# A change to a kernel

A Trainium2 kernel in raw Bass. Each change is traced through the code before it is run; then its result is given, and at the end why.

## The inputs

From the reference program:

~~~python
kernel_name = 'mk_flamingo_gated_d1_seqx_r4_ea1c3d'
~~~

The reference program's inputs, by name, type and shape:

~~~text
x: float32 [8, 256, 512]
ctx_2048: float32 [8, 256, 512]
g_xattn: float32 [1]
g_ffn: float32 [1]
L0_ffn_w1: float32 [2048, 512]
L0_ffn_b1: float32 [2048]
L0_ffn_w2: float32 [512, 2048]
L0_ffn_b2: float32 [512]
~~~

## The kernel

This version passes the check below. Parts that the changes do not touch are left out, as marked.

~~~python
from contextlib import ExitStack
import concourse.bass as bass
from concourse import mybir
F32 = mybir.dt.float32
BF16 = mybir.dt.bfloat16
F16 = mybir.dt.float16
ACT = mybir.ActivationFunctionType
ALU = mybir.AluOpType
AX = mybir.AxisListType
P = 128
B, S, D = 8, 256, 512
H, HD = 16, 32
INNER = 2048
NT = S // P
NC = D // P
NI = INNER // P
NN = INNER // 512
PAIRS = H // 2
GROUPS = H // 4
CAUSAL = P + S
SCALE = float(HD) ** -0.5
PARTS = 3
STACKED = 16 * NT
HALF = H // 2
KEYS_AT = 2
WB = 4
K_TOP = 16.0
TINY = 1e-30
MASKED = -1.0e30
BIAS = 9
CREDIT = 1
EPS_LN = 1e-5
EPS_RMS = 1e-6
EPS_Q = 1e-5
QMAX = 127.0
ROUND16 = 1536.0
class Chain:
    def __init__(self, eng, sem):
        self.eng, self.sem, self.count = eng, sem, 0
    def mark(self, ins):
        self.count += 1
        ins.then_inc(self.sem, 1)
        return self.count
    def wait(self, value=None):
        self.eng.wait_ge(self.sem, self.count if value is None else value)
    def link(self, ins):
        self.mark(ins)
        self.wait()
def build(nc, x, ctxT, ctx, g_xattn, g_ffn, w1T, b1, w2T, b2, out):
    with ExitStack() as stack:
        def sb(name, shape, dt=F32):
            return stack.enter_context(nc.sbuf_tensor(name, shape, dt))
        def sem(name):
            return stack.enter_context(nc.semaphore(name))
        ident_f = sb("ident_f", [P, P])
        ident_b = sb("ident_b", [P, P], BF16)
# ... lines 57 to 79 left out
        exp_scale = [sb(f"exp_scale{i}", [P, 1]) for i in range(2)]
# ... lines 81 to 88 left out
        k_pow2 = sb("k_pow2", [P, 1])
# ... lines 90 to 111 left out
        dq_parts = sb("dq_parts", [P, NT, 3, 3], BF16)
# ... lines 113 to 134 left out
        ps_s = [stack.enter_context(nc.psum_tensor(f"ps_s{i}", [P, 2, 512], F32)) for i in range(2)]
        ps_q = [stack.enter_context(nc.psum_tensor(f"ps_q{i}", [P, 2, S], F32)) for i in range(2)]
        ps_f = [stack.enter_context(nc.psum_tensor(f"ps_f{i}", [P, 512], F32)) for i in range(2)]
# ... lines 138 to 140 left out
        def block(src, b):
            return src[:, :, :, b * HD:(b + 1) * HD]
        def blocks(src, t, which):
            return src[:, t].rearrange("p h (c e) -> p h c e", e=HD)[:, :, which, :]
        ps_o = ps_f[1][:, :].rearrange("p (t e) -> p t e", t=NT)
        dq_ps = ps_q[1][0:BIAS, 1, 0:P].bitcast(BF16).rearrange("p (t q) -> p t q", q=P)
# ... lines 147 to 182 left out
        max_ready = sem("max_ready")
        shifted_ready = sem("shifted_ready")
        exp_done = sem("exp_done")
        probs_ready = sem("probs_ready")
        pv_ready = sem("pv_ready")
        oT_ready = sem("oT_ready")
        o_ready = sem("o_ready")
        att_ready = sem("att_ready")
        mid_ready = sem("mid_ready")
        stats_y = sem("stats_y")
        gain_y_ready = sem("gain_y_ready")
        y_int_ready = sem("y_int_ready")
        dq_y_ready = sem("dq_y_ready")
        dq_h_ready = sem("dq_h_ready")
        lim_y_ready = sem("lim_y_ready")
        dq_split = sem("dq_split")
        bias_ready = sem("bias_ready")
        y_turned = sem("y_turned")
        yT_ready = sem("yT_ready")
        up_ready = sem("up_ready")
        gelu_done = sem("gelu_done")
        ssq_done = sem("ssq_done")
        amax_h_ready = sem("amax_h_ready")
        qs_h_ready = sem("qs_h_ready")
        h_first_ready = sem("h_first_ready")
        h_int_ready = sem("h_int_ready")
        w2_summed = sem("w2_summed")
        w2_part_ready = sem("w2_part_ready")
        h_moved = [[sem(f"h_moved{t}{half}") for half in range(2)] for t in range(NT)]
        down_ready = sem("down_ready")
        y_done = sem("y_done")
        dve_order = sem("dve_order")
        pool_order = sem("pool_order")
        engines = stack.enter_context(nc.Block())
        x_d = x.rearrange("b (t p) d -> b p t d", p=P)
        v_d = ctx.rearrange("b (t p) (h e) -> b p t h e", p=P, e=HD)
        out_d = out.rearrange("b (t p) d -> b t p d", p=P)
        w1_d = w1T.rearrange("(c p) n -> c p n", p=P)
        w2_d = w2T.rearrange("(c i p) n -> c p i n", p=P, i=4)
        last_attn = B - 1
        alone = B - 2
        def down_bank(f, t):
            return ps_s[f - alone][:, t, :] if f >= alone else ps_f[0][:, :]
        @engines.sync
        def _(sp):
            def load_x(n):
                if n >= 3:
                    sp.wait_ge(mid_ready, GROUPS * (n - 2))
                sp.dma_start(x_in[n % 3][:], x_d[n]).then_inc(x_loaded[n % 3], 16)
            def load_v(n):
                if n >= 2:
                    sp.wait_ge(v_ready, n - 1)
                    sp.wait_ge(kl_ready, NT * (n - 1))
                sp.dma_start(v_in[n % 2][:], v_d[n]).then_inc(v_loaded[n % 2], 16)
            def turn(stacked, src, t, half, done):
                heads = slice(HALF * half, HALF * half + HALF)
                sp.dma_start_transpose(stacked[:, heads, t * P:(t + 1) * P],
                                       src[:, t, heads, :].rearrange("p h e -> p (h e)")
                                       ).then_inc(done[half], 16)
            def turn_qk(n, half):
                if half == 0:
                    if n >= 2:
                        sp.wait_ge(shifted_ready, PAIRS * (n - 1))
                    for t in range(NT):
                        sp.wait_ge(ql_ready, NT * n + t + 1)
# ... lines 248 to 258 left out
            def place_b1():
                sp.wait_ge(bias_cleared, 2)
                sp.wait_ge(b1_split, 1)
                for row in range(BIAS):
                    sp.dma_start(b1_parts[row:row + 1, :], b1_cut[:, row // 3, :]).then_inc(b1_placed, 16)
            def move_h(f, t):
                if f == last_attn:
                    sp.wait_ge(down_ready, NT * alone + t + 1)
                for half in range(2):
                    sp.wait_ge((h_first_ready, h_int_ready)[half], NT * f + t + 1)
                    cols = slice(half * INNER // 2, (half + 1) * INNER // 2)
                    sp.dma_start_transpose(hT[t][:, 8 * half:8 * half + 8, :],
                                           h_int[t][:, cols]).then_inc(h_moved[t][half], 16)
            def store(f, t):
                sp.wait_ge(y_done, NT * f + t + 1)
                sp.dma_start(out_d[f, t], y_out[t][:]).then_inc(out_stored[t], 16)
            sp.sem_inc(out_stored[0], 16 * CREDIT)
# ... lines 276 to 324 left out
        def _(pool):
# ... lines 326 to 336 left out
            def norm1(n):
                pool.wait_ge(stats_q, n + 1)
                pool.tensor_tensor(rstd_q[:], var_q[:], minus_half[:], ALU.pow).then_inc(rstd_ready, 1)
# ... lines 340 to 353 left out
            def copy_v(n):
                pool.wait_ge(v_loaded[n % 2], 16 * (n // 2 + 1))
                if n == 0:
                    pool.wait_ge(consts_made, 6)
                    pool.wait_ge(tanh_done, 1)
                else:
                    pool.wait_ge(pv_ready, PAIRS * n)
                pool.tensor_scalar(v_aug[:, :, :, 0:HD], v_in[n % 2][:], tanhs[:, 0:1], 0.0,
                                   ALU.mult, ALU.add).then_inc(v_ready, 1)
            def rms_gain(f, t):
                at = slice(t, t + 1)
                pool.wait_ge(ssq_done, 2 * (NT * f + t + 1))
                order.link(pool.tensor_scalar(w_h[:, at], ssq[:, t, 0:1], ssq[:, t, 1:2],
                                              INNER * EPS_RMS, ALU.add, ALU.add))
                order.link(pool.tensor_tensor(gain_h[:, at], w_h[:, at], minus_half[:, 0:1], ALU.pow))
            def rms_limit(f, t):
                at = slice(t, t + 1)
                pool.wait_ge(amax_h_ready, 2 * (NT * f + t) + 1)
                order.link(pool.tensor_scalar(lim_h[:, at], amax_h[:, t, 0:1], gain_h[:, at], EPS_Q,
                                              ALU.mult, ALU.max))
                pool.wait_ge(amax_h_ready, 2 * (NT * f + t + 1))
                order.link(pool.tensor_scalar(lim_h[:, at], amax_h[:, t, 1:2], gain_h[:, at],
                                              lim_h[:, at], ALU.mult, ALU.max))
                order.link(pool.tensor_tensor(inv_h[:, at], lim_h[:, at], minus_one[:, 0:1], ALU.pow))
                order.link(pool.tensor_scalar(qs_h[:, at], inv_h[:, at], gain_h[:, at], QMAX,
                                              ALU.mult, ALU.mult))
                pool.sem_inc(qs_h_ready, 1)
            def rms_back(f, t):
                if f == 0:
                    pool.wait_ge(scales_made, 2)
                pool.tensor_scalar(dq_h[f % 2][:, t:t + 1], lim_h[:, t:t + 1], w_scale[:, 1:2], 0.0,
                                   ALU.mult, ALU.add).then_inc(dq_h_ready, 1)
            def round_h(f, t):
                cols = slice(INNER // 2, INNER)
                if f == last_attn:
                    pool.wait_ge(h_moved[t][1], 16 * f)
                pool.tensor_scalar(h_int[t][:, cols], h[t][:, cols], qs_h[:, t:t + 1], ROUND16,
                                   ALU.mult, ALU.add).then_inc(h_int_ready, 1)
            def gain_of_y(n):
                pool.wait_ge(stats_y, n + 1)
                pool.tensor_tensor(gain_y[:], w_y[:], minus_half[:], ALU.pow).then_inc(gain_y_ready, 1)
            def split_dq(n):
                pool.wait_ge(lim_y_ready, n + 1)
                if n == 0:
                    pool.wait_ge(scales_made, 1)
                else:
                    pool.wait_ge(y_turned, NT * n)
                order.link(pool.tensor_scalar(inv_dq[:], inv_y[:], inv_w[:], 0.0, ALU.mult, ALU.add))
                def thrice(v):
                    return v[:, :, None].to_broadcast((P, NT, 3))
                order.link(pool.tensor_scalar(dq_parts[:, :, :, 0], thrice(inv_dq), 1.0, 0.0,
                                              ALU.mult, ALU.add))
                order.link(pool.tensor_tensor(rest_dq[:], inv_dq[:], dq_parts[:, :, 0, 0], ALU.subtract))
                order.link(pool.tensor_scalar(dq_parts[:, :, :, 1], thrice(rest_dq), 1.0, 0.0,
                                              ALU.mult, ALU.add))
                pool.tensor_tensor(dq_parts[:, :, :, 2], thrice(rest_dq), dq_parts[:, :, :, 1],
                                   ALU.subtract).then_inc(dq_split, 1)
            def add_b2(f):
                if f == 0:
                    pool.wait_ge(b2_done, 1)
                pool.wait_ge(y_int_ready, NT * (f + 1))
                order.link(pool.tensor_tensor(x_mid[f % 3][:], x_mid[f % 3][:],
                                              b2_gated[:, None, :].to_broadcast((P, NT, D)),
                                              ALU.add))
            def mask_probs(n, p):
                pool.wait_ge(exp_done, PAIRS * n + p + 1)
                for j in range(2):
                    diag = pT[p % 4][:, j, :].rearrange("p (s q) -> p s q", q=P)[:, 0::2, :]
                    last = pool.affine_select(out=diag, in_=diag, pattern=[[0, 2], [1, P]],
                                              compare_op=ALU.is_ge, fill=0.0, base=0,
                                              channel_multiplier=-1)
                last.then_inc(probs_ready, 1)
            def add_residual(n, g):
                pool.wait_ge(att_ready, GROUPS * n + g + 1)
                if g == 0:
                    pool.wait_ge(x_loaded[n % 3], 16 * (n // 3 + 1))
                cols = slice(g * P, (g + 1) * P)
                pool.tensor_tensor(x_mid[n % 3][:, :, cols], x_in[n % 3][:, :, cols],
                                   att[:, :, cols], ALU.add).then_inc(mid_ready, 1)
# ... lines 433 to 511 left out
        def _(act):
            def load_weights(piece):
                at = piece % WB
                if piece >= WB:
                    act.wait_ge(w_signed, piece - WB + 1)
                    act.wait_ge(w_summed[at], piece // WB)
                src = w1_d[piece] if piece < 4 else w2_d[piece - 4]
                dst = stage[at]
                if piece >= 4:
                    dst = dst.rearrange("p (i n) -> p i n", i=4)
                act.dma_start(dst, src).then_inc(w_loaded[at], 16)
            def sign_weights(piece):
                at = piece % WB
                act.wait_ge(w_loaded[at], 16 * (piece // WB + 1))
                dst = w1_sign[:, piece, :] if piece < 4 else \
                    w2_sign[:, 4 * (piece - 4):4 * (piece - 3), :].rearrange("p i n -> p (i n)")
                act.activation(dst, stage[at], ACT.Sign).then_inc(w_signed, 1)
            def sum_weights(piece):
                at = piece % WB
                if piece:
                    act.wait_ge(w_summed[(piece - 1) % WB], (piece - 1) // WB + 1)
                act.activation(junk[:], stage[at], ACT.Abs,
                               accum_out=mag_part[:, piece // 4, piece % 4:piece % 4 + 1]
                               ).then_inc(w_summed[at], 1)
            def take_weights(piece):
                sign_weights(piece)
                sum_weights(piece)
# ... lines 539 to 544 left out
            def q_high(n):
                act.wait_ge(xn_ready, n + 1)
                if n >= 1:
                    for stacked in q_stacked[(n - 1) % 2]:
                        act.wait_ge(stacked, STACKED * ((n - 1) // 2 + 1))
                for t in range(NT):
                    act.activation(blocks(q_src, t, slice(0, 2)),
                                   xn[:, t].rearrange("p (h e) -> p h e", e=HD)[:, :, None, :]
                                   .to_broadcast((P, H, 2, HD)), ACT.Copy).then_inc(qh_ready, 1)
            def k_high(n):
                act.wait_ge(k_scale_ready, n + 1)
                if n >= 1:
                    for stacked in k_stacked[(n - 1) % 2]:
                        act.wait_ge(stacked, STACKED * ((n - 1) // 2 + 1))
                for t in range(NT):
                    act.activation(blocks(k_src, t, slice(0, 3, 2)),
                                   v_in[n % 2][:, t][:, :, None, :].to_broadcast((P, H, 2, HD)),
                                   ACT.Copy, scale=k_scale[:]).then_inc(kh_ready, 1)
            def turn_y(f, t):
                act.wait_ge(y_turned, NT * f + t + 1)
                act.activation(yT[:, :, t, :], ps_q[t][:, 0, :].bitcast(F16)
                               .rearrange("p (c q) -> p c q", q=P), ACT.Copy,
                               bias=-ROUND16).then_inc(yT_ready, 1)
            def copy_dq():
                act.activation(dq_partsT[0:BIAS], dq_ps, ACT.Copy).then_inc(bias_ready, 1)
            def copy_part():
                act.wait_ge(w2_summed, 1)
                act.activation(w2_part[:], ps_s[0][:, 0, :], ACT.Copy).then_inc(w2_part_ready, 1)
            def gelu(f, k):
                t, part = k // NN, k % NN
                act.wait_ge(up_ready, NT * NN * f + k + 1)
                if k == 0:
                    act.wait_ge(dq_y_ready, f + 1)
                if f == last_attn and part == 0:
                    act.wait_ge(h_first_ready, NT * alone + t + 1)
                    act.wait_ge(h_int_ready, NT * alone + t + 1)
                act.activation(h[t][:, part * 512:(part + 1) * 512], ps_f[k % 2][:, :], ACT.Gelu,
                               scale=dq_y[f % 2][:, t:t + 1]).then_inc(gelu_done, 1)
            def square(f, t, half):
                cols = slice(half * INNER // 2, (half + 1) * INNER // 2)
                act.wait_ge(gelu_done, NN * (NT * f + t) + NN // 2 * (half + 1))
                act.activation(junk[:, cols], h[t][:, cols], ACT.Square,
                               accum_out=ssq[:, t, half:half + 1]).then_inc(ssq_done, 1)
            def exp(n, p):
                act.wait_ge(shifted_ready, PAIRS * n + p + 1)
                if n or p >= 4:
                    act.wait_ge(pv_ready, PAIRS * n + p - 3)
                act.activation(pT[p % 4][:], ps_s[0][:, :, 0:CAUSAL], ACT.Exp,
                               scale=exp_scale[n % 2][:]).then_inc(exp_done, 1)
            def keep_oT(n, p):
                act.wait_ge(pv_ready, PAIRS * n + p + 1)
                if n or p >= 4:
                    act.wait_ge(o_ready, GROUPS * n + p // 2 - 1)
                act.activation(oT[p % 4][:], ps_q[p % 2][:, 0, :], ACT.Copy).then_inc(oT_ready, 1)
            q_high(0)
            k_high(0)
# ... lines 601 to 641 left out
            sign_weights(5)
            exp(1, 4)
            keep_oT(1, 2)
            exp(1, 5)
            keep_oT(1, 3)
            sum_weights(5)
            exp(1, 6)
            keep_oT(1, 4)
            q_high(3)
            exp(1, 7)
            keep_oT(1, 5)
            sign_weights(6)
            keep_oT(1, 6)
            keep_oT(1, 7)
            k_high(3)
            sign_weights(7)
            for n in range(2, B):
                f = n - 2
                turn_y(f, 0)
                turn_y(f, 1)
                copy_dq()
                gelu(f, 0)
                gelu(f, 1)
                gelu(f, 2)
                square(f, 0, 0)
                gelu(f, 3)
                square(f, 0, 1)
                gelu(f, 4)
                if f == 0:
                    copy_part()
                gelu(f, 5)
                gelu(f, 6)
                gelu(f, 7)
                exp(n, 0)
                square(f, 1, 0)
                exp(n, 1)
                exp(n, 2)
                keep_oT(n, 0)
                square(f, 1, 1)
                exp(n, 3)
                keep_oT(n, 1)
                exp(n, 4)
                keep_oT(n, 2)
                exp(n, 5)
                keep_oT(n, 3)
                exp(n, 6)
                keep_oT(n, 4)
                exp(n, 7)
                keep_oT(n, 5)
                if n + 2 < B:
                    q_high(n + 2)
                keep_oT(n, 6)
                if n + 2 < B:
                    k_high(n + 2)
                keep_oT(n, 7)
            turn_y(6, 0)
            turn_y(6, 1)
            copy_dq()
            gelu(6, 0)
            gelu(6, 1)
            gelu(6, 2)
            square(6, 0, 0)
            gelu(6, 3)
            square(6, 0, 1)
            gelu(6, 4)
            gelu(6, 5)
            gelu(6, 6)
            gelu(6, 7)
            square(6, 1, 0)
            square(6, 1, 1)
            turn_y(7, 0)
            turn_y(7, 1)
            copy_dq()
            gelu(7, 0)
            gelu(7, 1)
            gelu(7, 2)
            square(7, 0, 0)
            gelu(7, 3)
            square(7, 0, 1)
            gelu(7, 4)
            gelu(7, 5)
            gelu(7, 6)
            square(7, 1, 0)
            gelu(7, 7)
            square(7, 1, 1)
        @engines.tensor
        def _(pe):
            pe.wait_ge(consts_made, 5)
            def spread_k(n):
                pe.wait_ge(k_amax_ready, n + 1)
                pe.transpose(k_all_ps, k_amax[:, 0:1].to_broadcast((P, P)),
                             ident_f[:]).then_inc(k_spread, 1)
            def scores(n, p):
                if p % GROUPS == 0:
                    pe.wait_ge(q_stacked[n % 2][p // GROUPS], STACKED * (n // 2 + 1))
                    pe.wait_ge(k_stacked[n % 2][p // GROUPS], STACKED * (n // 2 + 1))
                if p:
                    pe.wait_ge(scores_used, PAIRS * n + p)
                elif n:
                    pe.wait_ge(max_ready, 2 * n - 1)
                if n + 1 < B and p == (KEYS_AT if n else 0):
                    spread_k(n + 1)
                rows = slice(0, PARTS * HD)
                for j in range(2):
                    s, q, k = ps_s[1][:, j, :], q_stack[n % 2][rows, 2 * p + j], \
                        k_stack[n % 2][rows, 2 * p + j]
                    pe.matmul(s[:, 0:P], q[:, 0:P], k[:, 0:P], start=True, stop=False,
                              skip_group_check=True)
                    pe.matmul(s[:, P:CAUSAL], q[:, P:S], k[:, 0:S], start=False, stop=False,
                              skip_group_check=True)
                    diag = s[:, 0:CAUSAL].rearrange("p (s k) -> p s k", k=P)[:, 0::2, :]
                    last = pe.matmul(diag, ident_b[:], mask[:, None, :].to_broadcast((P, 2, P)),
                                     start=False, stop=True, skip_group_check=True)
                last.then_inc(scores_ready, 1)
            def turn_max(n):
                pe.wait_ge(max_split, n + 1)
                for t in range(NT):
                    last = pe.transpose(maxT_ps[:, t * P:(t + 1) * P], max_hl[:, t, :], ident_h[:])
                last.then_inc(max_turned, 1)
            def shifted(n, p):
                if p == 0:
# ... lines 763 to 767 left out
                if p or n:
                    pe.wait_ge(exp_done, PAIRS * n + p)
                for j in range(2):
                    s, q, k = ps_s[0][:, j, :], q_stack[n % 2][:, 2 * p + j], \
                        k_stack[n % 2][:, 2 * p + j]
                    pe.matmul(s[:, 0:S], k[:, 0:P], q[:, 0:S], start=True, stop=True)
                    last = pe.matmul(s[:, S:CAUSAL], k[:, P:S], q[:, P:S], start=True, stop=True)
                last.then_inc(shifted_ready, 1)
            def times_v(n, p):
                pe.wait_ge(probs_ready, PAIRS * n + p + 1)
                if p == 0:
                    pe.wait_ge(v_ready, n + 1)
                if p == 1 and 1 <= n <= 2:
                    pe.wait_ge(scales_made, n)
                if p >= 2 or n:
                    pe.wait_ge(oT_ready, PAIRS * n + p - 1)
                for k, keys, queries in ((0, slice(0, S), slice(0, S)), (1, slice(S, CAUSAL), slice(P, S))):
                    for j in range(2):
                        last = pe.matmul(ps_q[p % 2][2 * HD * j:2 * HD * (j + 1), 0, queries],
                                         v_aug[:, k, 2 * p + j, :], pT[p % 4][:, j, keys],
                                         start=k == 0, stop=k == 1)
                last.then_inc(pv_ready, 1)
            def turn_back(n, p):
                g = p // 2
                pe.wait_ge(oT_ready, PAIRS * n + p + 1)
                if p % 2 == 0:
                    if g or n:
                        pe.wait_ge(att_ready, GROUPS * n + g)
                    if g == 0 and n >= 2:
                        pe.wait_ge(gelu_done, NT * NN * (n - 1))
                for t in range(NT):
                    last = pe.transpose(ps_o[:, t, (p % 2) * P:(p % 2) * P + P],
                                        oT[p % 4][:, t * P:(t + 1) * P], ident_f[:])
                if p % 2:
                    last.then_inc(o_ready, 1)
            def turn_y(f, t):
                pe.wait_ge(y_int_ready, NT * f + t + 1)
                if f == last_attn:
                    pe.wait_ge(bias_ready, f)
                    pe.wait_ge(y_done, NT * alone)
                else:
                    pe.wait_ge(oT_ready, PAIRS * (f + 2))
                view = ps_q[t][:, 0, :].bitcast(F16).rearrange("p (c q) -> p c q", q=P)
                for c in range(NC):
                    last = pe.transpose(view[:, c, :], y_int[:, t, c * P:(c + 1) * P], ident_h[:])
                if t == 1:
                    pe.wait_ge(dq_split, f + 1)
                    for tile in range(NT):
                        last = pe.transpose(dq_ps[:, tile, :],
                                            dq_parts[:, tile].rearrange("p a b -> p (a b)"), ident_b[:])
                last.then_inc(y_turned, 1)
            def up(f, k):
                t, part = k // NN, k % NN
                if k == 0:
                    pe.wait_ge(yT_ready, NT * f + 1)
                    pe.wait_ge(bias_ready, f + 1)
                    if f == last_attn:
                        pe.wait_ge(gelu_done, NT * NN * f - 1)
                    elif f:
                        pe.wait_ge(y_done, NT * f - 1)
                elif k == 1:
                    if f == last_attn:
                        pe.wait_ge(gelu_done, NT * NN * f)
                    else:
                        pe.wait_ge(att_ready, GROUPS * (f + 2))
                else:
                    pe.wait_ge(gelu_done, NT * NN * f + k - 1)
                cols = slice(part * 512, (part + 1) * 512)
                for c in range(NC):
                    pe.matmul(ps_f[k % 2][:, :], yT[:, c, t, :], w1_sign[:, c, cols],
                              start=c == 0, stop=False)
                pe.matmul(ps_f[k % 2][:, :], dq_partsT[:, t, :], b1_parts[:, cols],
                          start=False, stop=True).then_inc(up_ready, 1)
            def down(f, t, half):
                bank = down_bank(f, t)
                if half == 0:
                    if f >= alone:
                        pe.wait_ge(exp_done, PAIRS * B)
                        pe.wait_ge(scores_used, PAIRS * B)
                    else:
                        pe.wait_ge(gelu_done, NT * NN * (f + t) + 7)
                        pe.wait_ge(y_done, NT * f + t)
                    pe.matmul(bank, offset[:], w2_part[:], start=True, stop=False)
                pe.wait_ge(h_moved[t][half], 16 * (f + 1))
                for i in range(8 * half, 8 * half + 8):
                    last = pe.matmul(bank, hT[t][:, i, :], w2_sign[:, i, :],
                                     start=False, stop=i == NI - 1)
                if half == 1:
                    last.then_inc(down_ready, 1)
            def sum_w2():
                pe.wait_ge(w_signed, 8)
                pe.wait_ge(exp_done, PAIRS * 2)
                for i in range(NI):
                    last = pe.matmul(ps_s[0][:, 0, :], ident_h[:], w2_sign[:, i, :],
                                     start=i == 0, stop=i == NI - 1, skip_group_check=True)
                last.then_inc(w2_summed, 1)
            def total_mag(w):
                pe.wait_ge(mag_added, w + 1)
                pe.matmul(mag_ps[:, w:w + 1], ones_f[:], mag[:, w:w + 1], start=True,
                          stop=True).then_inc(mag_spread, 1)
            spread_k(0)
            scores(0, 0)
            scores(0, 1)
            scores(0, 2)
            scores(0, 3)
            scores(0, 4)
            scores(0, 5)
            scores(0, 6)
            scores(0, 7)
            turn_max(0)
            shifted(0, 0)
            shifted(0, 1)
            times_v(0, 0)
            shifted(0, 2)
            times_v(0, 1)
            shifted(0, 3)
            turn_back(0, 0)
# ... lines 885 to 928 left out
            shifted(1, 6)
            scores(2, 3)
            turn_back(1, 3)
            times_v(1, 5)
            shifted(1, 7)
            scores(2, 4)
            turn_back(1, 4)
            times_v(1, 6)
            turn_back(1, 5)
            times_v(1, 7)
            scores(2, 5)
            turn_back(1, 6)
            turn_back(1, 7)
            scores(2, 6)
            scores(2, 7)
            pe.wait_ge(b1_placed, 16 * BIAS)
            for n in range(2, B):
                f = n - 2
                turn_y(f, 0)
                turn_y(f, 1)
                up(f, 0)
                up(f, 1)
                turn_max(n)
                up(f, 2)
                if f == 0:
                    sum_w2()
                up(f, 3)
                up(f, 4)
                up(f, 5)
                up(f, 6)
                if f == 0:
                    total_mag(1)
                up(f, 7)
                shifted(n, 0)
                if f:
                    down(f - 1, 1, 0)
                if n + 1 < B:
# ... lines 966 to 989 left out
                times_v(n, 4)
                down(f, 0, 1)
                shifted(n, 6)
                turn_back(n, 3)
                times_v(n, 5)
                if n + 1 < B:
                    scores(n + 1, 5)
                shifted(n, 7)
                turn_back(n, 4)
                times_v(n, 6)
                if n + 1 < B:
                    scores(n + 1, 6)
                turn_back(n, 5)
                times_v(n, 7)
                if n + 1 < B:
                    scores(n + 1, 7)
                turn_back(n, 6)
                turn_back(n, 7)
            turn_y(6, 0)
            turn_y(6, 1)
            up(6, 0)
            up(6, 1)
            up(6, 2)
            up(6, 3)
            up(6, 4)
            up(6, 5)
            up(6, 6)
            down(5, 1, 0)
            up(6, 7)
            down(5, 1, 1)
            turn_y(7, 0)
            turn_y(7, 1)
            up(7, 0)
            up(7, 1)
            up(7, 2)
            up(7, 3)
            down(6, 0, 0)
            down(6, 0, 1)
            up(7, 4)
            up(7, 5)
            up(7, 6)
            up(7, 7)
            down(6, 1, 0)
            down(6, 1, 1)
            down(7, 0, 0)
            down(7, 0, 1)
            down(7, 1, 0)
            down(7, 1, 1)
        @engines.vector
        def _(dve):
            order = Chain(dve, dve_order)
            def stats1(n):
# ... lines 1042 to 1044 left out
                for t in range(NT):
                    order.mark(dve.bn_stats(bn_q[:, t, :], x_in[n % 3][:, t, :]))
                order.wait()
                if n:
                    dve.wait_ge(xn_ready, n)
                for t in range(NT):
                    order.mark(dve.bn_aggr(mv_q[:, t, :], bn_q[:, t, :]))
                order.wait()
                dve.tensor_scalar(var_q[:], mv_q[:, :, 1], EPS_LN, None, ALU.add).then_inc(stats_q, 1)
            def norm1(n):
                dve.wait_ge(rstd_ready, n + 1)
                if n:
                    dve.wait_ge(qh_ready, NT * n)
                    dve.wait_ge(ql_ready, NT * n)
                for t in range(NT):
                    last = dve.tensor_scalar(xn[:, t, :], x_in[n % 3][:, t, :], mv_q[:, t, 0:1],
                                             rstd_q[:, t:t + 1], ALU.subtract, ALU.mult)
                last.then_inc(xn_ready, 1)
            def q_low(n):
                for t in range(NT):
                    dve.wait_ge(qh_ready, NT * n + t + 1)
                    dve.tensor_tensor(q_src[:, t, :, 2 * HD:3 * HD],
                                      xn[:, t].rearrange("p (h e) -> p h e", e=HD),
                                      q_src[:, t, :, 0:HD], ALU.subtract).then_inc(ql_ready, 1)
            def k_largest(n):
                dve.wait_ge(v_loaded[n % 2], 16 * (n // 2 + 1))
                if n:
                    dve.wait_ge(k_spread, n)
                dve.tensor_reduce(k_amax[:], v_in[n % 2][:].rearrange("p t h e -> p (t h e)"), AX.X,
                                  ALU.max, apply_absolute_value=True).then_inc(k_amax_ready, 1)
            def k_largest_all(n):
                dve.wait_ge(k_spread, n + 1)
                if n:
                    dve.wait_ge(scores_ready, PAIRS * (n - 1) + (KEYS_AT if n > 1 else 0) + 1)
                dve.tensor_reduce(k_top[:], k_all_ps, AX.X, ALU.max).then_inc(k_top_ready, 1)
            def k_scales(n):
                dve.wait_ge(k_top_ready, n + 1)
                if n:
                    dve.wait_ge(kh_ready, NT * n)
                order.mark(dve.tensor_scalar(k_pow2[:], k_top[:], TINY, None, ALU.max))
                order.wait()
                bits = k_pow2[:].bitcast(mybir.dt.int32)
                order.mark(dve.tensor_scalar(bits, bits, 0x7F800000, None, ALU.bitwise_and))
                order.wait()
                order.mark(dve.reciprocal(k_scale[:], k_pow2[:]))
                order.wait()
                dve.tensor_scalar(k_scale[:], k_scale[:], K_TOP, None,
                                  ALU.mult).then_inc(k_scale_ready, 1)
            def scale_exp(n):
                dve.tensor_scalar(exp_scale[n % 2][:], k_pow2[:], SCALE / K_TOP, None, ALU.mult)
            def k_low(n):
                for t in range(NT):
                    dve.wait_ge(kh_ready, NT * n + t + 1)
                    dve.scalar_tensor_tensor(out=k_src[:, t, :, HD:2 * HD], in0=v_in[n % 2][:, t],
                                             scalar=k_scale[:], in1=k_src[:, t, :, 0:HD],
                                             op0=ALU.mult, op1=ALU.subtract).then_inc(kl_ready, 1)
            def row_max(n, *pairs):
                for p in pairs:
                    dve.wait_ge(scores_ready, PAIRS * n + p + 1)
                    if p == 0 and n:
                        dve.wait_ge(max_split, n)
                    dve.tensor_reduce(neg_max[:, :, 2 * p:2 * p + 2].rearrange("p s h -> p h s"),
                                      ps_s[1][:, :, 0:CAUSAL].rearrange("p h (s k) -> p h s k", k=P),
                                      AX.X, ALU.max, negate=True).then_inc(scores_used, 1)
            def split_max(n):
                dve.wait_ge(scores_used, PAIRS * (n + 1))
                order.mark(dve.tensor_tensor(neg_max[:, 1], neg_max[:, 1], neg_max[:, 2], ALU.min))
                order.wait()
                if n:
                    dve.wait_ge(max_turned, n)
                order.mark(dve.tensor_copy(max_hl[:, :, 0:H], neg_max[:, 0:NT]))
                order.wait()
                dve.tensor_tensor(max_hl[:, :, H:2 * H], neg_max[:, 0:NT], max_hl[:, :, 0:H],
                                  ALU.subtract).then_inc(max_split, 1)
            def spread_max(n):
                dve.wait_ge(max_turned, n + 1)
                order.mark(dve.tensor_copy(maxT[PARTS * HD:P, :], maxT_ps))
                order.wait()
                for heads in (slice(0, 4), slice(4, H)):
                    dve.tensor_copy(q_stack[n % 2][PARTS * HD:P, heads, :],
                                    maxT[PARTS * HD:P, None, :].to_broadcast((
                                        2 * H, heads.stop - heads.start, S))).then_inc(max_ready, 1)
            def scale_att(n, g):
                dve.wait_ge(o_ready, GROUPS * n + g + 1)
                order.mark(dve.reciprocal(inv_sum[:], o_group[:, :, :, HD]))
                order.wait()
                if n:
                    dve.wait_ge(mid_ready, GROUPS * (n - 1) + g + 1)
                dve.tensor_tensor(
                    att[:, :, g * P:(g + 1) * P].rearrange("p t (h e) -> p t h e", e=HD),
                    o_group[:, :, :, 0:HD], inv_sum[:, :, :, None].to_broadcast((P, NT, 4, HD)),
                    ALU.mult).then_inc(att_ready, 1)
            def y_stats(n):
                dve.wait_ge(mid_ready, GROUPS * (n + 1))
                for t in range(NT):
                    order.mark(dve.bn_stats(bn_y[:, t, :], x_mid[n % 3][:, t, :]))
                order.wait()
                for t in range(NT):
                    order.mark(dve.bn_aggr(mv_y[:, t, :], bn_y[:, t, :]))
                order.wait()
                if n:
                    dve.wait_ge(gain_y_ready, n)
                dve.tensor_scalar(w_y[:], mv_y[:, :, 1], D * (1 + EPS_RMS), D * EPS_RMS * EPS_LN,
                                  ALU.mult, ALU.add).then_inc(stats_y, 1)
            def y_centre(n):
                for t in range(NT):
                    order.mark(dve.tensor_scalar(xc[:, t, :], x_mid[n % 3][:, t, :], mv_y[:, t, 0:1],
                                                 None, ALU.subtract))
                order.wait()
                order.mark(dve.tensor_reduce(amax_y[:], xc[:], AX.X, ALU.max, apply_absolute_value=True))
            def y_limit(n):
                dve.wait_ge(gain_y_ready, n + 1)
                if n:
                    dve.wait_ge(dq_split, n)
                order.wait()
                for t in range(NT):
                    order.mark(dve.tensor_scalar(lim_y[:, t:t + 1], amax_y[:, t:t + 1],
                                                 gain_y[:, t:t + 1], EPS_Q, ALU.mult, ALU.max))
                order.wait()
                dve.reciprocal(inv_y[:], lim_y[:]).then_inc(lim_y_ready, 1)
            def scale_y(n):
                dve.wait_ge(lim_y_ready, n + 1)
                dve.tensor_scalar(dq_y[n % 2][:], lim_y[:], w_scale[:, 0:1], None,
                                  ALU.mult).then_inc(dq_y_ready, 1)
            def y_round(n):
                dve.wait_ge(lim_y_ready, n + 1)
                order.mark(dve.scalar_tensor_tensor(out=qs_y[:], in0=gain_y[:], scalar=QMAX,
                                                    in1=inv_y[:], op0=ALU.mult, op1=ALU.mult))
                order.wait()
                if n:
                    dve.wait_ge(y_turned, NT * n)
                for t in range(NT):
                    dve.tensor_scalar(y_int[:, t, :], xc[:, t, :], qs_y[:, t:t + 1], ROUND16,
                                      ALU.mult, ALU.add).then_inc(y_int_ready, 1)
            def largest_h(f, t, half):
                cols = slice(half * INNER // 2, (half + 1) * INNER // 2)
                dve.wait_ge(gelu_done, NN * (NT * f + t) + NN // 2 * (half + 1))
                dve.tensor_reduce(amax_h[:, t, half:half + 1], h[t][:, cols], AX.X, ALU.max,
                                  apply_absolute_value=True).then_inc(amax_h_ready, 1)
            def round_h(f, t):
                dve.wait_ge(qs_h_ready, NT * f + t + 1)
                if f == last_attn:
                    dve.wait_ge(h_moved[t][0], 16 * f)
                dve.tensor_scalar(h_int[t][:, 0:INNER // 2], h[t][:, 0:INNER // 2], qs_h[:, t:t + 1],
                                  ROUND16, ALU.mult, ALU.add).then_inc(h_first_ready, 1)
            def finish(f, t):
                dve.wait_ge(down_ready, NT * f + t + 1)
                dve.wait_ge(dq_h_ready, NT * f + t + 1)
                dve.wait_ge(out_stored[t], 16 * (f + CREDIT))
                dve.scalar_tensor_tensor(out=y_out[t][:], in0=down_bank(f, t),
                                         scalar=dq_h[f % 2][:, t:t + 1],
                                         in1=x_mid[f % 3][:, t, :], op0=ALU.mult,
                                         op1=ALU.add).then_inc(y_done, 1)
            def sum_weights(piece):
                at = piece % WB
                dve.wait_ge(w_loaded[at], 16 * (piece // WB + 1))
                dve.tensor_reduce(mag_part[:, piece // 4, piece % 4:piece % 4 + 1], stage[at],
                                  AX.X, ALU.add, apply_absolute_value=True
                                  ).then_inc(w_summed[at], 1)
            def add_weights(w):
                for summed in w_summed:
                    dve.wait_ge(summed, w + 1)
                dve.tensor_reduce(mag[:, w:w + 1], mag_part[:, w, :], AX.X, ALU.add).then_inc(mag_added, 1)
            def gate_b2():
                dve.wait_ge(tanh_done, 1)
                dve.tensor_scalar(b2_gated[:], b2_row[:], tanhs[:, 1:2], None,
                                  ALU.mult).then_inc(b2_done, 1)
            def weight_scale(w):
                at = slice(w, w + 1)
                dve.wait_ge(mag_spread, w + 1)
                order.mark(dve.tensor_scalar(w_scale[:, at], mag_ps[:, at], 1.0 / (INNER * D),
                                             1.0 / QMAX, ALU.mult, ALU.mult))
                order.wait()
                if w == 0:
                    order.mark(dve.tensor_scalar(w_scale[:, at], w_scale[:, at], TINY, None, ALU.max))
                    order.wait()
                    dve.reciprocal(inv_w[:], w_scale[:, at]).then_inc(scales_made, 1)
                else:
                    dve.tensor_scalar(w_scale[:, at], w_scale[:, at], tanhs[:, 1:2], None,
                                      ALU.mult).then_inc(scales_made, 1)
            def split_b1():
                dve.wait_ge(small_loaded, 64)
                order.mark(dve.tensor_copy(b1_cut[:, 0], b1_raw[:]))
                order.wait()
                order.mark(dve.tensor_tensor(b1_raw[:], b1_raw[:], b1_cut[:, 0], ALU.subtract))
                order.wait()
                order.mark(dve.tensor_copy(b1_cut[:, 1], b1_raw[:]))
                order.wait()
                dve.tensor_tensor(b1_cut[:, 2], b1_raw[:], b1_cut[:, 1], ALU.subtract).then_inc(b1_split, 1)
            stats1(0)
# ... lines 1235 to 1388 left out
def kernel(x, ctx_2048, g_xattn, g_ffn, L0_ffn_w1, L0_ffn_b1, L0_ffn_w2, L0_ffn_b2):
# ... lines 1390 to 1405 left out
    aps = [nc.dram_tensor(k, v.shape, mybir.dt.from_np(v.dtype), kind="ExternalInput").ap()
           for k, v in arrays.items()]
    out = nc.dram_tensor("out_y", (B, S, D), F32, kind="ExternalOutput").ap()
# ... lines 1409 to 1412 left out
~~~

## The check

Each version is built for the chip and then run in the instruction-level simulator with its race detector on. The run must end, and the outputs must be finite and agree with the reference within bounds. A version can fail by a data race, a semaphore race, a deadlock, NaN or inf, wrong values, a read of memory that it has not written, or a refusal by the build. The simulator fills memory that was never written with NaN and refuses most reads of bytes that still belong to an earlier tile.

## Change 1, to the kernel above

~~~diff
--- before.py
+++ after.py
@@ -198,6 +198,7 @@
         dq_split = sem("dq_split")
         bias_ready = sem("bias_ready")
         y_turned = sem("y_turned")
+        dq_turned = sem("dq_turned")
         yT_ready = sem("yT_ready")
         up_ready = sem("up_ready")
         gelu_done = sem("gelu_done")
@@ -397,7 +398,7 @@
                 if n == 0:
                     pool.wait_ge(scales_made, 1)
                 else:
-                    pool.wait_ge(y_turned, NT * n)
+                    pool.wait_ge(dq_turned, n)
                 order.link(pool.tensor_scalar(inv_dq[:], inv_y[:], inv_w[:], 0.0, ALU.mult, ALU.add))
                 def thrice(v):
                     return v[:, :, None].to_broadcast((P, NT, 3))
@@ -565,7 +566,8 @@
                 act.activation(yT[:, :, t, :], ps_q[t][:, 0, :].bitcast(F16)
                                .rearrange("p (c q) -> p c q", q=P), ACT.Copy,
                                bias=-ROUND16).then_inc(yT_ready, 1)
-            def copy_dq():
+            def copy_dq(f):
+                act.wait_ge(dq_turned, f + 1)
                 act.activation(dq_partsT[0:BIAS], dq_ps, ACT.Copy).then_inc(bias_ready, 1)
             def copy_part():
                 act.wait_ge(w2_summed, 1)
@@ -657,9 +659,9 @@
             sign_weights(7)
             for n in range(2, B):
                 f = n - 2
+                copy_dq(f)
                 turn_y(f, 0)
                 turn_y(f, 1)
-                copy_dq()
                 gelu(f, 0)
                 gelu(f, 1)
                 gelu(f, 2)
@@ -694,9 +696,9 @@
                 if n + 2 < B:
                     k_high(n + 2)
                 keep_oT(n, 7)
+            copy_dq(6)
             turn_y(6, 0)
             turn_y(6, 1)
-            copy_dq()
             gelu(6, 0)
             gelu(6, 1)
             gelu(6, 2)
@@ -709,9 +711,9 @@
             gelu(6, 7)
             square(6, 1, 0)
             square(6, 1, 1)
+            copy_dq(7)
             turn_y(7, 0)
             turn_y(7, 1)
-            copy_dq()
             gelu(7, 0)
             gelu(7, 1)
             gelu(7, 2)
@@ -800,21 +802,27 @@
                                         oT[p % 4][:, t * P:(t + 1) * P], ident_f[:])
                 if p % 2:
                     last.then_inc(o_ready, 1)
+            def turn_dq(f):
+                pe.wait_ge(dq_split, f + 1)
+                if f == last_attn:
+                    pe.wait_ge(yT_ready, NT * f)
+                else:
+                    pe.wait_ge(oT_ready, PAIRS * (f + 2))
+                for tile in range(NT):
+                    last = pe.transpose(dq_ps[:, tile, :],
+                                        dq_parts[:, tile].rearrange("p a b -> p (a b)"), ident_b[:])
+                last.then_inc(dq_turned, 1)
             def turn_y(f, t):
                 pe.wait_ge(y_int_ready, NT * f + t + 1)
                 if f == last_attn:
-                    pe.wait_ge(bias_ready, f)
-                    pe.wait_ge(y_done, NT * alone)
+                    pe.wait_ge(yT_ready, NT * (f - 1) + t + 1)
                 else:
-                    pe.wait_ge(oT_ready, PAIRS * (f + 2))
+                    pe.wait_ge(oT_ready, PAIRS * (f + 2) - 1 + t)
+                if t == 1:
+                    pe.wait_ge(bias_ready, f + 1)
                 view = ps_q[t][:, 0, :].bitcast(F16).rearrange("p (c q) -> p c q", q=P)
                 for c in range(NC):
                     last = pe.transpose(view[:, c, :], y_int[:, t, c * P:(c + 1) * P], ident_h[:])
-                if t == 1:
-                    pe.wait_ge(dq_split, f + 1)
-                    for tile in range(NT):
-                        last = pe.transpose(dq_ps[:, tile, :],
-                                            dq_parts[:, tile].rearrange("p a b -> p (a b)"), ident_b[:])
                 last.then_inc(y_turned, 1)
             def up(f, k):
                 t, part = k // NN, k % NN
@@ -832,6 +840,8 @@
                         pe.wait_ge(att_ready, GROUPS * (f + 2))
                 else:
                     pe.wait_ge(gelu_done, NT * NN * f + k - 1)
+                if k == NN:
+                    pe.wait_ge(yT_ready, NT * f + 2)
                 cols = slice(part * 512, (part + 1) * 512)
                 for c in range(NC):
                     pe.matmul(ps_f[k % 2][:, :], yT[:, c, t, :], w1_sign[:, c, cols],
@@ -846,7 +856,8 @@
                         pe.wait_ge(scores_used, PAIRS * B)
                     else:
                         pe.wait_ge(gelu_done, NT * NN * (f + t) + 7)
-                        pe.wait_ge(y_done, NT * f + t)
+                        if f or t:
+                            pe.wait_ge(y_done, NT * f + t)
                     pe.matmul(bank, offset[:], w2_part[:], start=True, stop=False)
                 pe.wait_ge(h_moved[t][half], 16 * (f + 1))
                 for i in range(8 * half, 8 * half + 8):
@@ -863,6 +874,9 @@
                 last.then_inc(w2_summed, 1)
             def total_mag(w):
                 pe.wait_ge(mag_added, w + 1)
+                pe.wait_ge(oT_ready, PAIRS * (w + 1))
+                if w:
+                    pe.wait_ge(yT_ready, NT)
                 pe.matmul(mag_ps[:, w:w + 1], ones_f[:], mag[:, w:w + 1], start=True,
                           stop=True).then_inc(mag_spread, 1)
             spread_k(0)
@@ -944,6 +958,7 @@
             pe.wait_ge(b1_placed, 16 * BIAS)
             for n in range(2, B):
                 f = n - 2
+                turn_dq(f)
                 turn_y(f, 0)
                 turn_y(f, 1)
                 up(f, 0)
@@ -1005,6 +1020,7 @@
                     scores(n + 1, 7)
                 turn_back(n, 6)
                 turn_back(n, 7)
+            turn_dq(6)
             turn_y(6, 0)
             turn_y(6, 1)
             up(6, 0)
@@ -1017,6 +1033,7 @@
             down(5, 1, 0)
             up(6, 7)
             down(5, 1, 1)
+            turn_dq(7)
             turn_y(7, 0)
             turn_y(7, 1)
             up(7, 0)
@@ -1081,6 +1098,7 @@
                 dve.wait_ge(k_top_ready, n + 1)
                 if n:
                     dve.wait_ge(kh_ready, NT * n)
+                order.wait()
                 order.mark(dve.tensor_scalar(k_pow2[:], k_top[:], TINY, None, ALU.max))
                 order.wait()
                 bits = k_pow2[:].bitcast(mybir.dt.int32)
@@ -1091,7 +1109,7 @@
                 dve.tensor_scalar(k_scale[:], k_scale[:], K_TOP, None,
                                   ALU.mult).then_inc(k_scale_ready, 1)
             def scale_exp(n):
-                dve.tensor_scalar(exp_scale[n % 2][:], k_pow2[:], SCALE / K_TOP, None, ALU.mult)
+                order.mark(dve.tensor_scalar(exp_scale[n % 2][:], k_pow2[:], SCALE / K_TOP, None, ALU.mult))
             def k_low(n):
                 for t in range(NT):
                     dve.wait_ge(kh_ready, NT * n + t + 1)
~~~

### Trace

1. Hunks in order.
 - New semaphore `dq_turned`.
 - Pool `split_dq` waits `dq_turned >= n` instead of `y_turned >= 2n`.
 - ACT `copy_dq(f)` gains a wait and moves ahead of `turn_y(f, 0)` at three call sites.
 - PE `turn_dq(f)` takes the `dq_ps` transposes out of `turn_y`; the `turn_y` waits change (`ps_q[0]`, `ps_q[1]`).
 - `up` waits `yT_ready >= 2f+2` at k = 4.
 - `down` drops a wait for zero.
 - `total_mag` gains `oT_ready` and `yT_ready` waits.
 - Three `turn_dq` call sites.
 - DVE `k_scales` gains `order.wait()`; `scale_exp` is marked.

2. PSUM map. Each `ps_s[i]` is 2*512*4 = 4096 bytes, two banks; each `ps_q[i]` is 2*256*4 = 2048 bytes, one bank; each `ps_f[i]` is one bank. `dq_ps` is in `ps_q[1]`, so `turn_dq`, `copy_dq`, `turn_y(f, 1)`, odd `times_v` and odd `keep_oT` share a bank. The Trainium skill's PSUM page states that two engines in one bank and quadrant at once collide, even at disjoint columns.

3. Is `dq_parts` safe from Pool? For f = 0, `dq_split` becomes 1, `turn_dq(0)` reads, then `dq_turned` is 1. `split_dq(1)` waits for 1 before rewriting; `split_dq(7)` waits for 7, reached by `turn_dq(6)`. `last.then_inc(dq_turned, 1)` is on the second transpose, and matmuls complete in program order by the TensorE page, so the first is covered.

4. Does `turn_dq(f)` collide in `ps_q[1]`? For f = 0 it waits `oT_ready >= 16`, all copies of n = 0 and 1. For f = 6 it waits 64, every `keep_oT`. For f = 7 it waits `yT_ready >= 14`, so ACT has finished `turn_y(6, 1)`. `turn_y(f, 1)` then waits `bias_ready >= f+1`, incremented by `copy_dq(f)`, the reader of the bank. At f = 7, `turn_y` waits 13 and 14 for the preceding reads of its two banks. These accesses are ordered.

5. Does moving `copy_dq` expose `dq_partsT` or `yT`? `up(f-1, 7)` precedes `turn_dq(f)` on PE, so `dq_turned >= f+1` follows every read of the old `dq_partsT`. The old `bias_ready` also implied both `turn_y` copies; now it precedes them. `up(f, 0)` to `up(f, 3)` read t = 0 and wait `yT_ready >= 2f+1`; `up(f, 4)` reads t = 1 and waits 2f+2. The lost implication is restored where needed for `yT`.

6. Does the new order deadlock? PE runs `turn_dq`, `turn_y(0)`, `turn_y(1)`; ACT runs `copy_dq`, `turn_y(0)`, `turn_y(1)`. `copy_dq(f)` needs only `turn_dq(f)`, which needs Pool's split and old ACT copies. `split_dq(f)` needs `dq_turned >= f` from the previous trip. No cycle is formed by these lines.

7. `total_mag(1)` sits after `up(0, 6)`, where `oT_ready >= 16` and `yT_ready >= 2` have been met. `total_mag(0)` waits 8, which needs `times_v(0, 7)`; its call is left out, but `times_v(1, 1)` waits `scales_made >= 1`, which allows a place between the two. The position of `mag_ps` is also left out. No fault is shown.

8. The DVE changes: `scale_exp` reads `k_pow2`, and the next `k_scales` now waits for that mark before overwriting it. `Chain.wait` takes the running count, so the extra increment shifts later waits consistently. `down(0, 0, 0)` only loses `y_done >= 0`, an empty wait.

9. What did the removed waits of `turn_y(7, t)` guard? They were `bias_ready >= 7`, covered through ACT order and `yT_ready >= 14`, and `y_done >= 12`. `finish` increments `y_done` once per tile, so 12 means `finish(5, 1)` is done. That instruction reads `in0=down_bank(f, t)`; since 5 < `alone` = 6, the bank is `ps_f[0]`.

10. Who writes `ps_f[0]` next? PE order is `up(6, 6)`, `down(5, 1, 0)`, `up(6, 7)`, `down(5, 1, 1)`, `turn_dq(7)`, `turn_y(7, 0)`, `turn_y(7, 1)`, `up(7, 0)`. `up(7, 0)` writes `ps_f[0]` with `start=c == 0`. At `f == last_attn` it waits only `gelu_done >= 55`, meaning `gelu(6, 6)`, plus `yT_ready >= 15` and `bias_ready >= 8`. The branch `elif f: pe.wait_ge(y_done, NT * f - 1)` is skipped. Does anything else on PE wait for 12? `down(5, 1, 0)` waits `y_done >= 11`, only `finish(5, 0)`. `down(6, ...)` takes the `ps_s` branch and has no `y_done` wait.

11. Could another engine close it? `gelu_done` 55 and 56 come from ACT on `up(6, ...)`, whose printed waits do not include `finish(5, 1)`. `copy_dq(7)` depends on `dq_turned`, and `turn_dq(7)` on Pool's `dq_split`, then `lim_y_ready >= 8`. The remaining path is DVE queue order: if `finish(5, 1)` stands ahead of `y_round(7)`, then `y_int_ready >= 15` would follow it, since VectorE is FIFO. The DVE call list is left out. `y_round(7)` needs only attention 7, complete before `up(6, 0)` in the PE program, while `finish(5, 1)` needs `down(5, 1, 1)`, the last PE work before `turn_dq(7)`. Nothing printed puts `finish(5, 1)` first.

12. Weighing. The bank handling around `dq_ps` holds. The one exposed access is `up(7, 0)` overwriting `ps_f[0]` while `finish(5, 1)` may still read it, a PE write against a DVE read with its explicit wait removed. Unless the unprinted DVE order supplies the edge, the forecast is a data race on that bank, met ahead of the wrong values it could cause.

Verdict before the run: it fails with a data race (chance of passing: 42 in 100).

### Result

The version failed with a data race.

~~~text
PsumBankConflict: PSUM bank conflict (core 0): PE WRITE(ps_f0) and the earlier DVE READ(ps_f0) both use PSUM bank 6, partitions 0-31, and nothing orders them: the earlier instruction is DVE instruction #506 and engine PE is only synchronized with DVE instructions through #503.
Prior Instruction I-5327 : DVE TensorScalarPtr wait:S[out_stored1]>=96 out=[dt.float32@y_out1_set:[[512, 128], [1, 512]]] in=[dt.float32@ps_f0_set:[[512, 128], [1, 512]], dt.float32@dq_h1_set+1:[[2, 128], [1, 1]], dt.float32@x_mid2_set+512:[[1024, 128], [1, 512]]] op0=AluOpType.mult reverse0=False op1=AluOpType.add reverse1=False apply_transpose=False is_tensor_scalar_addr=False is_scalar_tensor_tensor=True is_tensor_tensor_scan=False negate_second_output=False  update:S[y_done]++1
Current Instruction I-4112 :  PE Matmult wait:S[gelu_done]>=55 out=[dt.float32@ps_f0_set:[[512, 128], [1, 512]]] in=[dt.float16@w1_sign_set:[[8192, 128], [1, 512]], dt.float16@yT_set:[[1024, 128], [1, 128]]] start_tensor_calc=True stop_tensor_calc=False tile_size=(128, 128) tile_position=(0, 0) 
~~~

## Trying a fix

Steps 9 to 11 found this: I-5327, DVE #506, is `finish(5, 1)` reading `ps_f[0]`; I-4112 is `up(7, 0)`, whose `gelu_done>=55` leaves PE at DVE #503. The repair restores the deleted `y_done` 12 at the overwriting matmul, leaving `turn_y(7, t)` free of it.

~~~diff
--- before.py
+++ after.py
@@ -832,4 +832,5 @@
                     if f == last_attn:
                         pe.wait_ge(gelu_done, NT * NN * f - 1)
+                        pe.wait_ge(y_done, NT * alone)
                     elif f:
                         pe.wait_ge(y_done, NT * f - 1)
~~~

`y_done >= 12` counts `finish(5, 1)`, so its read ends before `up(7, 0)` writes. No deadlock is expected: that `finish` needs `down(5, 1, 1)`, earlier on PE, and the original waited for the same count still earlier. The thirteenth increment needs `down(6, 0, 1)`, later on PE, so it follows the wait. The remaining risk is a fault behind this one, in a left-out line or in the last trip. Chance of passing: 90 in 100.

The patched version passed the check.

The run confirms that the restored count closes the conflict and that no other fault shows in the check; the patched version was not run on a chip. The patch cures the fault with a real edge. It holds `up(7, 0)`, and the PE work queued behind it, until `finish(5, 1)` is done; `turn_dq(7)` and both `turn_y(7, t)` may still precede 12. The printed lines show no second place to mend, and no hunk was tested alone.

## Why change 1 failed

The skill's PSUM page decides it: a TensorE write and a VectorE read of one bank and quadrant must be ordered. Before the change, the wait for 12 in `turn_y(7, t)` did this, because PE reaches `up(7, 0)` later in its queue. On a chip an overlap gives, by that page, a collision error and wrong read data; an early write would also destroy the sum.

The trace in hindsight. The trace's forecast of a data race was right. Steps 9 and 10 decided it. One clause is false: step 11 says that `y_round(7)` "needs only attention 7", but it also waits `y_turned >= 14`, which `turn_y(6, 1)` gives. PE runs that before `up(6, 0)` too, so the argument stands. Step 11 kept a doubt over the left-out DVE call list; the message settles it, since PE was synchronized short of the read. Step 7 rested on the left-out places of `total_mag(0)` and `mag_ps`; the patched version passes, which settles that doubt for the check. The chance of 42 was cautious for a path whose only possible rescue was unprinted.

To carry over. When a wait is removed or replaced, list every access that it ordered, including those later on the same queue in other functions, and check that another edge still orders each one that needs it.
